# A change to a kernel

A Trainium2 kernel in Tile for eight cores. Each change is traced through the code before it is run; then its result is given, and at the end why.

## The inputs

From the reference program:

~~~python
kernel_name = 'mk_flamingo_gated_d1_seqx_r8_79acd5'
~~~

The reference program's inputs, by name, type and shape, before any split over the cores:

~~~text
x: bfloat16 [2, 512, 128]
ctx_1024: bfloat16 [2, 154, 128]
g_xattn: bfloat16 [1]
g_ffn: bfloat16 [1]
L0_xattn_Wq: bfloat16 [128, 128]
L0_xattn_Wk: bfloat16 [128, 128]
L0_xattn_Wv: bfloat16 [128, 128]
L0_xattn_Wo: bfloat16 [128, 128]
L0_ffn_Wr: bfloat16 [128, 8]
L0_ffn_W1: bfloat16 [8, 128, 512]
L0_ffn_b1: bfloat16 [8, 512]
L0_ffn_W2: bfloat16 [8, 512, 128]
L0_ffn_b2: bfloat16 [8, 128]
~~~

## The kernel

This version passes the check below.

~~~python
import numpy as np
import ml_dtypes
import concourse.bass as bass
import concourse.tile as tile
from concourse import mybir
from concourse.kernels.custom_comms.operand import DstId, remote_transfer
from concourse.libnrt import ArmIdentity, get_fabric
BF = mybir.dt.bfloat16
F32 = mybir.dt.float32
U32 = mybir.dt.uint32
U16 = mybir.dt.uint16
ACTF = mybir.ActivationFunctionType
ALU = mybir.AluOpType
AX = mybir.AxisListType
NEG = -1.0e30
BIG = 1.0e38
_ARMS = [ArmIdentity(k, n=128) for k in range(128)]
_PA = {a.logical: a.pa for a in _ARMS}
GROUPS = [list(range(8))]
def input_shard_spec():
    return {
        "x": ("core_a", ("core_b", "hbm"), None),
        "ctx_1024": ("core_a", None, None),
    }
def _pa(logical):
    return _PA[logical]
def _mask(src, dst):
    return get_fabric().get_dma_mask(src.rid, int(src.se_id), dst.rid, int(dst.se_id))
def _key_order():
    return np.array([2 * p + s for s in range(2) for p in range(77)])
def _token_order():
    return np.array([8 * p + t for t in range(8) for p in range(16)])
def _static_table():
    t = np.zeros((128, 525), np.float32)
    eye = np.eye(128, dtype=np.float32)
    t[:, 0:128] = -eye
    t[:, 128:256] = eye
    t[:, 256:384] = eye - 1.0 / 128.0
    tok = _token_order()
    t[:, 384:512] = tok[:, None] <= tok[None, :]
    for j in range(4):
        t[26 * j:26 * j + 26, 512 + j] = 1.0
    t[:, 516:524] = np.arange(8, dtype=np.float32)[None, :]
    root = np.sqrt(128.0 * 1e-5)
    t[:, 524] = root
    for row in (0, 1):
        col = t[:, 524].astype(ml_dtypes.bfloat16).astype(np.float64)
        t[:, 524] = col
        t[row, 524] += 128.0 * (root - col.mean())
    return t.astype(ml_dtypes.bfloat16)
def _core_table():
    order = _key_order()
    out = np.zeros((8, 128, 538), np.float32)
    for core in range(8):
        q = 128 * (core % 4) + np.arange(128)
        ok = order[None, :] <= q[:, None]
        m = np.where(ok, 0.0, NEG)
        out[core, :, 0:154] = m
        out[core, :, 154:282] = m[:, :128].T
        out[core, :, 282:410] = np.where(ok, BIG, 0.0)[:, :128].T
        out[core, 0:8, 410:538] = (np.arange(8) < core)[:, None]
    return out.astype(ml_dtypes.bfloat16)
def kernel(tc, ins, outs):
    nc = tc.nc
    out = outs[0]
    ET = mybir.EngineType
    stat_d = nc.inline_tensor(_static_table(), name="stat_tab")
    core_d = nc.inline_tensor(_core_table(), name="core_tab")
    with tc.sbuf_pool(name="sb", bufs=1) as sb, tc.psum_pool(name="ps", bufs=1) as ps:
        cnts = sb.tile([128, 16], BF, name="cnts")
        every = sb.tile([128, 8, 128], BF, name="every")
        nc.gpsimd.memset(every[:], 0.0)
        with tc.manual_schedule(engines={ET.PE, ET.DVE, ET.Activation, ET.SP, ET.Pool}):
            _body(tc, ins, out, sb, ps, stat_d, core_d, cnts, every)
def _body(tc, ins, out, sb, ps, stat_d, core_d, cnts, every):
    nc = tc.nc
    pe, dve, act, pool = nc.tensor, nc.vector, nc.scalar, nc.gpsimd
    x_in = ins["x"]
    ctx_in = ins["ctx_1024"]
    Wq, Wk, Wv, Wo = (ins["L0_xattn_" + n] for n in ("Wq", "Wk", "Wv", "Wo"))
    Wr, W1, b1, W2, b2 = (ins["L0_ffn_" + n] for n in ("Wr", "W1", "b1", "W2", "b2"))
    def sbt(shape, dt, name):
        return sb.tile(shape, dt, name=name)
    home = dict(ctxT_p=0, wkT_p=1, xcT_p=2, wqT_p=3, xT_p=7, rb1_p=5, kT_p=0, qr_p=1, s_p0=2, s_p1=3, s_p2=4,
                wvT_p=1, mix=1, t_p0=6, t_p1=5, t_p2=7, t_p3=6, t_p4=5, t_p5=0, t_p6=2, wo2_p=3,
                oA_p=7, oB_p=4, oT_p=6, xr_p=5, cnt_p=0, x1c_p=0, warm=7)
    for e, b in ((0, 2), (2, 3), (3, 7), (4, 4), (5, 6), (6, 1), (1, 5), (7, 0)):
        home["h_p%d" % e] = b
    def pst(shape, name, dt=F32, bank=None):
        bank = home[name] if bank is None else bank
        return ps.tile(shape, dt, name=name, tag="bank%d" % bank)
    def by_half(t):
        return t[:].rearrange("c (t p) -> c p t", p=16)
    def in_order(t):
        return t[:].rearrange("c (p t) -> c p t", p=16)
    x_sb = sbt([128, 128], BF, "x_sb")
    ctx_sb = sbt([77, 2, 128], BF, "ctx_sb")
    wq_sb = sbt([128, 128], BF, "wq_sb")
    wk_sb = sbt([128, 128], BF, "wk_sb")
    wv_sb = sbt([128, 128], BF, "wv_sb")
    wo_sb = sbt([128, 128], BF, "wo_sb")
    wr_sb = sbt([128, 8], BF, "wr_sb")
    w1_sb = sbt([128, 8, 512], BF, "w1_sb")
    w2_sb = sbt([128, 8, 4, 128], BF, "w2_sb")
    b1_sb = sbt([128, 8, 4], BF, "b1_sb")
    b2_sb = sbt([128, 128], BF, "b2_sb")
    g_sb = sbt([128, 2], BF, "g_sb")
    stat = sbt([128, 525], BF, "stat")
    core = sbt([128, 538], BF, "core")
    negI = stat[:, 0:128]
    eyecen = stat[:, 128:384]
    cen = stat[:, 256:384]
    triu = stat[:, 384:512]
    jmask = stat[0:104, 512:516]
    iota8 = stat[:, 516:524]
    epscol = stat[:, 524:525]
    maskq = core[:, 0:154]
    maskqr = core[:, 128:154]
    maskm = core[:, 154:282]
    maskmin = core[:, 282:410]
    gate = core[:, 410:538]
    act.preload_act_table(ACTF.Exp)
    pool.dma_start(out=ctx_sb[:], in_=ctx_in[0].rearrange("(p s) c -> p s c", s=2))
    nc.sync.dma_start(out=x_sb[:], in_=x_in[0])
    nc.sync.dma_start(out=wk_sb[:], in_=Wk[:, :])
    pid = act.partition_id()
    act.dma_start(out=core[:], in_=core_d[bass.ds(pid, 1), :, :].rearrange("a p f -> (a p) f"))
    nc.sync.dma_start(out=wq_sb[:], in_=Wq[:, :])
    nc.sync.dma_start(out=wv_sb[:], in_=Wv[:, :])
    nc.sync.dma_start(out=stat[:], in_=stat_d[:, :])
    nc.sync.dma_start(out=wo_sb[:], in_=Wo[:, :])
    nc.sync.dma_start(out=wr_sb[:], in_=Wr[:, :])
    nc.sync.dma_start(out=g_sb[:, 0:1], in_=ins["g_xattn"][0:1].unsqueeze(0).to_broadcast([128, 1]))
    nc.sync.dma_start(out=g_sb[:, 1:2], in_=ins["g_ffn"][0:1].unsqueeze(0).to_broadcast([128, 1]))
    nc.sync.dma_start(out=w1_sb[:], in_=W1.rearrange("e d f -> d e f"))
    nc.sync.dma_start(out=b1_sb[:], in_=b1.rearrange("e (p c) -> p e c", c=4))
    zero = sbt([128, 512], BF, "zero")
    dve.memset(zero[:].bitcast(F32), 0.0)
    st1 = sbt([128, 9], F32, "st1")
    dve.memset(st1[:, 6:8], 0.0)
    dve.memset(st1[:, 8:9], 128.0 * 1e-5)
    ident = sbt([128, 128], BF, "ident")
    pool.affine_select(out=ident[:], in_=zero[:, 0:128], compare_op=ALU.not_equal, fill=1.0, base=0,
                       pattern=[[-1, 128]], channel_multiplier=1)
    mhalf = sbt([128, 1], F32, "mhalf")
    pool.memset(mhalf[:], -0.5)
    hm0 = sbt([128, 16], F32, "hm0")
    pool.memset(hm0[:], 1.0)
    hm1 = sbt([128, 16], F32, "hm1")
    pool.affine_select(out=hm1[:], in_=hm0[:], compare_op=ALU.is_ge, fill=0.0, base=0,
                       pattern=[[-8, 16]], channel_multiplier=1)
    hm = sbt([128, 16], F32, "hm")
    pool.affine_select(out=hm[:], in_=hm1[:], compare_op=ALU.is_ge, fill=0.0, base=7,
                       pattern=[[8, 16]], channel_multiplier=-1)
    hd = sbt([128, 8], F32, "hd")
    pool.tensor_tensor(out=hd[:, 0:2], in0=hm[:, 8:10], in1=hm[:, 0:2], op=ALU.subtract)
    pool.tensor_copy(hd[:, 2:3], hm[:, 10:11])
    pool.tensor_tensor(out=hd[:, 3:8], in0=hm[:, 11:16], in1=hm[:, 2:7], op=ALU.subtract)
    krem = sbt([128, 4, 128], BF, "krem")
    pool.memset(krem[:, :, 104:128], 0.0)
    mxr = sbt([128, 4, 128], BF, "mxr")
    pool.memset(mxr[:, :, 104:128], 0.0)
    ones = sbt([128, 128], BF, "ones")
    dve.memset(ones[:], 1.0)
    inv = sbt([128, 128], BF, "inv")
    dve.memset(inv[:], 1.0 / 128.0)
    vaug = sbt([128, 16, 9], BF, "vaug")
    dve.memset(vaug[:, :, 8:9], 1.0)
    vrem = sbt([104, 16, 9], BF, "vrem")
    dve.memset(cnts[:], 0.0)
    qhi = sbt([128, 128], BF, "qhi")
    dve.memset(qhi[0:64, :], 0.0)
    wtb = sbt([128, 128], BF, "wtb")
    dve.memset(wtb[:], 0.0)
    dve.memset(b2_sb[:], 0.0)
    nc.sync.dma_start(out=b2_sb[0:16, :], in_=b2[:, :].unsqueeze(0).to_broadcast([2, 8, 128]))
    nc.sync.dma_start(out=w2_sb[:], in_=W2.rearrange("e (p c) d -> p e c d", c=4))
    warm = pst([128, 512], "warm")
    def fill(n, cols=512):
        for _ in range(n):
            pe.matmul(warm[:, 0:cols], zero[:, 0:128], zero[:, 0:cols], start=True, stop=True)
    s2 = pst([128, 3, 154], "s_p2")
    pe.matmul(s2[:], zero[:, 0:128], zero[:, 0:462].rearrange("p (h k) -> p h k", h=3), start=True, stop=False,
              skip_group_check=True)
    fill(3)
    fill(1, 256)
    fill(1, 64)
    dve.bn_stats(st1[:, 0:6], x_sb[:])
    mv1 = sbt([128, 2], F32, "mv1")
    dve.bn_aggr(mv1[:], st1[:])
    rstd1 = sbt([128, 1], BF, "rstd1")
    pool.tensor_tensor(out=rstd1[:], in0=mv1[:, 1:2], in1=mhalf[:], op=ALU.pow)
    xcen = sbt([128, 128], BF, "xcen")
    dve.tensor_scalar(out=xcen[:], in0=x_sb[:], scalar1=mv1[:, 0:1], scalar2=None, op0=ALU.subtract)
    wkT_p = pst([128, 128], "wkT_p", BF)
    pe.transpose(wkT_p[:], wk_sb[:], ident[:])
    wkT = sbt([128, 128], BF, "wkT")
    act.copy(wkT[:], wkT_p[:])
    ctxT_p = pst([128, 2, 78], "ctxT_p", BF)
    for s in range(2):
        pe.transpose(ctxT_p[:, s, 0:77], ctx_sb[:, s, :], ident[0:77, 0:77])
    ctxT = sbt([128, 154], BF, "ctxT")
    act.copy(ctxT[:].rearrange("p (s k) -> p s k", s=2), ctxT_p[:, :, 0:77])
    fill(1, 64)
    wqT_p = pst([128, 128], "wqT_p", BF)
    pe.transpose(wqT_p[:], wq_sb[:], ident[:])
    wqT = sbt([128, 128], BF, "wqT")
    act.copy(wqT[:], wqT_p[:])
    xcT_p = pst([128, 128], "xcT_p", BF)
    pe.transpose(xcT_p[:], xcen[:], ident[:])
    xcT = sbt([128, 128], BF, "xcT")
    dve.tensor_copy(xcT[:], xcT_p[:])
    rb1_p = pst([128, 128], "rb1_p")
    pe.matmul(rb1_p[:], rstd1[:].to_broadcast([128, 128]), ident[:], start=True, stop=True)
    rb1s = sbt([128, 128], F32, "rb1s")
    dve.tensor_copy(rb1s[:], rb1_p[:])
    kT_p = pst([128, 154], "kT_p")
    pe.matmul(kT_p[:], wkT[:], ctxT[:], start=True, stop=True)
    kT = sbt([128, 154], BF, "kT")
    act.copy(kT[:], kT_p[:])
    xT_p = pst([128, 128], "xT_p", BF)
    pe.transpose(xT_p[:], x_sb[:], ident[:])
    xT = sbt([128, 128], BF, "xT")
    dve.tensor_copy(by_half(xT), in_order(xT_p))
    hp = sbt([128, 8, 2], BF, "hp")
    pool.tensor_copy(hp[:], hm[:, 0:8].unsqueeze(2).to_broadcast([128, 8, 2]))
    ctxr = sbt([128, 4, 26], BF, "ctxr")
    pool.tensor_copy(ctxr[:], ctxT[:, 128:154].unsqueeze(1).to_broadcast([128, 4, 26]))
    jm = sbt([104, 16], F32, "jm")
    pool.affine_select(out=jm[:].rearrange("p (r j) -> p r j", r=4), in_=hm0[0:104, :].rearrange("p (r j) -> p r j", r=4),
                       compare_op=ALU.is_ge, fill=0.0, base=0, pattern=[[0, 4], [-26, 4]], channel_multiplier=1)
    pool.affine_select(out=vrem[:, :, 8:9].rearrange("p (r j) d -> p r (j d)", r=4),
                       in_=jm[:].rearrange("p (r j) -> p r j", r=4),
                       compare_op=ALU.is_ge, fill=0.0, base=25, pattern=[[0, 4], [26, 4]], channel_multiplier=-1)
    qr_p = pst([128, 128], "qr_p")
    pe.matmul(qr_p[:], wqT[:], xcT[:], start=True, stop=True)
    qT = sbt([128, 128], BF, "qT")
    seen = sbt([1, 10], F32, "seen")
    dve.tensor_tensor(out=qT[:], in0=qr_p[:], in1=rb1s[:], op=ALU.mult)
    kblk = sbt([128, 16, 154], BF, "kblk")
    def hcol(h):
        return hm[:, h:h + 1] if h < 8 else hd[:, h - 8:h - 7]
    def kheads(h, n):
        dve.tensor_tensor(
            out=kblk[:, h:h + n, :].rearrange("p h (a b) -> p h a b", b=2),
            in0=kT[:].rearrange("p (a b) -> p a b", b=2).unsqueeze(1).to_broadcast([128, n, 77, 2]),
            in1=hp[:, h:h + n, :].unsqueeze(2).to_broadcast([128, n, 77, 2]), op=ALU.mult)
    def kheada(h):
        act.activation(kblk[:, h, :], kT_p[:], ACTF.Copy, scale=hcol(h))
    kheads(1, 1)
    kheads(2, 3)
    kheads(5, 3)
    kheada(0)
    act.copy(s2[:], maskq.unsqueeze(1).to_broadcast([128, 3, 154]))
    kheada(8)
    kheada(9)
    kheada(10)
    def kheadp(h):
        pool.tensor_tensor(out=kblk[:, h, :], in0=kT[:], in1=hcol(h).to_broadcast([128, 154]), op=ALU.mult)
    for h in (12, 13, 14):
        kheadp(h)
    def kremc(r, n):
        pool.tensor_copy(krem[:, r:r + n, 0:104].rearrange("p r (j k) -> p r j k", j=4),
                         kblk[:, 4 * r:4 * r + 4 * n, 128:154].rearrange("p (r j) k -> p r j k", r=n))
    HEADS = ((0, 1), (2, 3, 4), (5, 6, 7), (8, 9, 10), (11, 12, 13), (14, 15), ())
    REST = ((2, 3), (3, 3), (6, 0), (6, 1))
    mx = sbt([128, 16], BF, "mx")
    scale = float(1.0 / np.sqrt(8.0))
    pm = sbt([128, 7, 4, 128], BF, "pm")
    s_ps, t_ps = {}, {}
    def smask(g, lo=0, n=3):
        if lo == 0:
            s_ps[g] = s_ps[g + 3] = pst([128, 3, 154], "s_p%d" % g)
        pe.matmul(s_ps[g][:, lo:lo + n, :], ident[:], maskq.unsqueeze(1).to_broadcast([128, n, 154]), start=(lo == 0),
                  stop=False, skip_group_check=True)
    def score(g, parts):
        h0, n = HEADS[g][0], len(HEADS[g])
        s_p = s_ps[g]
        lo = 0
        for m in parts:
            pe.matmul(s_p[:, lo:lo + m, :], qT[:], kblk[:, h0 + lo:h0 + lo + m, :], start=False, stop=(lo + m == n),
                      skip_group_check=True)
            lo += m
    def rowmax(g):
        h0, n = HEADS[g][0], len(HEADS[g])
        dve.tensor_reduce(out=mx[:, h0:h0 + n], in_=s_ps[g][:, 0:n, :], op=ALU.max, axis=AX.X)
    def mexp(eng, r, n=1):
        eng.tensor_tensor(
            out=mxr[:, r:r + n, 0:104].rearrange("p r (j k) -> p r j k", j=4),
            in0=mx[:, 4 * r:4 * r + 4 * n].rearrange("p (r j) -> p r j", r=n).unsqueeze(3).to_broadcast([128, n, 4, 26]),
            in1=maskqr.unsqueeze(1).unsqueeze(1).to_broadcast([128, n, 4, 26]), op=ALU.subtract)
    def tmask(g):
        t_ps[g] = pst([128, 4, 128], "t_p%d" % g)
        n = len(HEADS[g])
        pe.matmul(t_ps[g][:, 0:n, :], ident[:], maskm.unsqueeze(1).to_broadcast([128, n, 128]), start=True,
                  stop=False, skip_group_check=True)
    def tpre(g):
        masked = g in t_ps
        t_p = t_ps[g] if masked else pst([128, 4, 128], "t_p%d" % g)
        t_ps[g] = t_p
        q = qT if g < 3 else qhi
        for j, h in enumerate(HEADS[g]):
            pe.matmul(t_p[:, j, :], kblk[:, h, 0:128], q[:], start=(j == 0 and not masked), stop=False,
                      skip_group_check=True)
        for r, (b, j) in enumerate(REST):
            if b == g:
                pe.matmul(t_p[:, j, :], krem[:, r, :], qT[:] if r < 2 else qhi[:], start=(j == 0), stop=False,
                          skip_group_check=True)
    def tfin(g):
        t_p = t_ps[g]
        used = [mx[:, h:h + 1].to_broadcast([128, 128]) for h in HEADS[g]]
        used += [mxr[:, r, :] for r, (b, j) in enumerate(REST) if b == g]
        n = len(used)
        for j, m in enumerate(used):
            pe.matmul(t_p[:, j, :], m, negI, start=False, stop=(j == n - 1), skip_group_check=True)
        act.activation(pm[:, g, 0:n, :], t_p[:, 0:n, :], ACTF.Exp, scale=scale)
    def tmin(eng, g):
        n = len(HEADS[g])
        v = pm[:, g, 0:n, :].bitcast(U16)
        eng.tensor_tensor(out=v, in0=v, in1=maskmin.bitcast(U16).unsqueeze(1).to_broadcast([128, n, 128]), op=ALU.min)
    smask(0)
    smask(1, 0, 2)
    score(0, (1, 1))
    rowmax(0)
    smask(1, 2, 1)
    score(1, (1, 1, 1))
    rowmax(1)
    s_ps[2] = s_ps[5] = s2
    score(2, (3,))
    rowmax(2)
    kremc(0, 2)
    kheadp(11)
    mexp(pool, 0)
    kheadp(15)
    wvT_p = pst([128, 128], "wvT_p", BF)
    pe.transpose(wvT_p[:], wv_sb[:], ident[:])
    wvT = sbt([128, 128], BF, "wvT")
    act.copy(wvT[:], wvT_p[:])
    act.copy(qhi[64:128, :], qT[64:128, :])
    tmask(0)
    tpre(0)
    tfin(0)
    mix = pst([128, 280], "mix")
    v_p, vr_p, wrm_p = mix[:, 0:128], mix[0:104, 128:256], mix[:, 256:280]
    tpre(1)
    score(3, (3,))
    rowmax(3)
    tfin(1)
    wr_p = pst([128, 8], "wr_p", bank=0)
    pe.matmul(wr_p[:], cen, wr_sb[:], start=True, stop=True)
    wrf = sbt([128, 8], F32, "wrf")
    wrh = sbt([128, 16], BF, "wrh")
    act.copy(wrf[:], wr_p[:])
    act.copy(wrh[:, 0:8], wr_p[:])
    tpre(2)
    score(4, (3,))
    rowmax(4)
    mexp(pool, 1)
    kremc(2, 2)
    tg = sbt([128, 2], F32, "tg")
    act.activation(tg[:], g_sb[:], ACTF.Tanh)
    tfin(2)
    score(5, (2,))
    rowmax(5)
    tmin(pool, 1)
    tpre(3)
    tfin(3)
    pe.matmul(v_p, ctxT[:, 0:128], wvT[:], start=True, stop=True, skip_group_check=True)
    pe.matmul(vr_p, ctxr[:].rearrange("p j k -> p (j k)"), wvT[:], start=True, stop=True, skip_group_check=True)
    tpre(4)
    tfin(4)
    tmask(5)
    tpre(5)
    dve.tensor_copy(vaug[:, :, 0:8], v_p.rearrange("p (h d) -> p h d", h=16))
    mexp(dve, 2, 2)
    dve.tensor_tensor(out=vrem[:, :, 0:8].rearrange("p (r j) d -> p r j d", r=4),
                      in0=vr_p.rearrange("p (r j d) -> p r j d", r=4, j=4),
                      in1=jmask.unsqueeze(1).unsqueeze(3).to_broadcast([104, 4, 4, 8]), op=ALU.mult)
    tfin(5)
    tpre(6)
    tfin(6)
    wo2_p = pst([128, 256], "wo2_p")
    wo2 = sbt([128, 256], BF, "wo2")
    mf = sbt([128, 8], F32, "mf")
    tmin(pool, 2)
    pool.tensor_tensor(out=wrh[:, 8:16], in0=wrf[:], in1=wrh[:, 0:8], op=ALU.subtract)
    tmin(dve, 3)
    with tc.collective(replica_groups=GROUPS, shared_outs=[cnts[0:8, :], every[:]], sems=2) as cc:
        rc, rf = cc.sems
        slot = {h: (g, j) for g, hs in enumerate(HEADS) for j, h in enumerate(hs)}
        oA_p = pst([128, 8, 9], "oA_p")
        oB_p = pst([128, 8, 9], "oB_p")
        oT_p = pst([128, 128], "oT_p", BF)
        rs = sbt([128, 16], F32, "rs")
        o_n = sbt([128, 128], BF, "o_n")
        def weighted(o_p, base, lo, hi, order):
            for i, h in enumerate(order):
                g, j = slot[h]
                pe.matmul(o_p[:, h - base, :], pm[:, g, j, :], vaug[:, h, :], start=(i == 0), stop=False,
                          skip_group_check=True)
            for r in range(lo // 4, hi // 4):
                pe.matmul(o_p[:, 4 * r - base:4 * r - base + 4, :], pm[0:104, REST[r][0], REST[r][1], :], vrem[:, 4 * r:4 * r + 4, :],
                          start=False, stop=(r == hi // 4 - 1), skip_group_check=True)
        def recip(o_p, lo, hi):
            dve.reciprocal(rs[:, lo:hi].unsqueeze(2), o_p[:, :, 8:9])
        def norm(o_p, lo, hi):
            dve.tensor_tensor(
                out=o_n[:, 8 * lo:8 * hi].rearrange("p (h d) -> p h d", d=8), in0=o_p[:, :, 0:8],
                in1=rs[:, lo:hi].unsqueeze(2).to_broadcast([128, hi - lo, 8]), op=ALU.mult)
        xr_p = pst([128, 384], "xr_p")
        x1_p = xr_p[:, 256:384]
        xl_p = xr_p[:, 0:128]
        rb2_p = xr_p[:, 128:256]
        lg_p = wrm_p[:, 16:24]
        h_tiles, y_tiles = {}, {}
        def hstart(e):
            h_p = h_tiles[e] = pst([128, 4, 128], "h_p%d" % e)
            pe.matmul(h_p[:], ident[:], b1_sb[:, e, :].unsqueeze(2).to_broadcast([128, 4, 128]), start=True, stop=False)
        def ytile(es, bank):
            y_p = pst([128, len(es), 128], "y_p%d" % es[0], bank=bank)
            for i, e in enumerate(es):
                y_tiles[e] = y_p[:, i, :]
        weighted(oA_p, 0, 0, 8, range(8))
        tmin(dve, 4)
        recip(oA_p, 0, 8)
        pe.matmul(wo2_p[:], wo_sb[:], eyecen, start=True, stop=True)
        pe.matmul(wrm_p[:, 8:16], wo_sb[:], wrh[:, 0:8], start=True, stop=False, skip_group_check=True)
        pe.matmul(wrm_p[:, 8:16], wo_sb[:], wrh[:, 8:16], start=False, stop=True, skip_group_check=True)
        dve.tensor_scalar(out=mf[:], in0=wrm_p[:, 8:16], scalar1=tg[:, 0:1], scalar2=None, op0=ALU.mult)
        act.preload_act_table(ACTF.Gelu)
        norm(oA_p, 0, 8)
        weighted(oB_p, 8, 8, 16, (8, 9, 10, 14, 15, 11, 12, 13))
        mh = sbt([128, 16], BF, "mh")
        pool.tensor_copy(mh[:, 0:8], mf[:])
        pool.tensor_tensor(out=mh[:, 8:16], in0=mf[:], in1=mh[:, 0:8], op=ALU.subtract)
        pe.matmul(xl_p, cen, xT[:], start=True, stop=False, skip_group_check=True)
        recip(oB_p, 8, 16)
        norm(oB_p, 8, 16)
        dve.tensor_scalar(out=wo2[:], in0=wo2_p[:], scalar1=tg[:, 0:1], scalar2=None, op0=ALU.mult)
        x1c_p = pst([128, 129], "x1c_p")
        pe.matmul(x1c_p[:, 0:128], xT[:], cen, start=True, stop=False, skip_group_check=True)
        pe.matmul(x1c_p[:, 128:129], inv[:], epscol, start=False, stop=False, skip_group_check=True)
        hstart(0)
        hstart(3)
        pe.transpose(oT_p[:], o_n[:], ident[:])
        oT = sbt([128, 128], BF, "oT")
        dve.tensor_copy(by_half(oT), in_order(oT_p))
        pe.matmul(lg_p, xT[:], wrh[:, 0:8], start=True, stop=False, skip_group_check=True)
        pe.matmul(lg_p, xT[:], wrh[:, 8:16], start=False, stop=False, skip_group_check=True)
        pe.matmul(x1_p, xT[:], ident[:], start=False, stop=False, skip_group_check=True)
        hstart(4)
        pe.matmul(x1c_p[:, 0:128], oT[:], wo2[:, 128:256], start=False, stop=True, skip_group_check=True)
        pe.matmul(lg_p, oT[:], mh[:, 0:8], start=False, stop=False, skip_group_check=True)
        pe.matmul(lg_p, oT[:], mh[:, 8:16], start=False, stop=True, skip_group_check=True)
        pe.matmul(xl_p, wo2[:, 128:256], oT[:], start=False, stop=False, skip_group_check=True)
        pe.matmul(x1_p, oT[:], wo2[:, 0:128], start=False, stop=True, skip_group_check=True)
        sq = sbt([128, 129], F32, "sq")
        var2 = sbt([128, 1], F32, "var2")
        act.activation(sq[:], x1c_p[:], ACTF.Square, scale=float(1.0 / np.sqrt(128.0)), accum_out=var2[:])
        rstd2 = sbt([128, 1], BF, "rstd2")
        pool.tensor_tensor(out=rstd2[:], in0=var2[:], in1=mhalf[:], op=ALU.pow)
        top = sbt([128, 8], F32, "top")
        dve.max(top[:], lg_p)
        idx = sbt([128, 8], U32, "idx")
        dve.max_index(idx[:], top[:], lg_p)
        oh = sbt([128, 2, 8], BF, "oh")
        dve.tensor_tensor(
            out=oh[:], in0=iota8.unsqueeze(1).to_broadcast([128, 2, 8]),
            in1=idx[:, 0:2].unsqueeze(2).to_broadcast([128, 2, 8]), op=ALU.is_equal)
        ohf = oh[:].rearrange("p k e -> p (k e)")
        xl = sbt([128, 128], F32, "xl")
        act.copy(xl[:], xl_p)
        x1 = sbt([128, 128], F32, "x1")
        act.copy(x1[:], x1_p)
        hstart(2)
        hstart(5)
        cnt_p = pst([128, 16], "cnt_p")
        pe.matmul(cnt_p[:], ones[:], ohf, start=True, stop=True)
        hstart(6)
        cnt = sbt([1, 16], BF, "cnt")
        act.copy(cnt[:], cnt_p[0:1, :])
        gap = sbt([128, 1], F32, "gap")
        dve.tensor_tensor(out=gap[:], in0=top[:, 0:1], in1=top[:, 1:2], op=ALU.subtract)
        pe.matmul(rb2_p, rstd2[:].to_broadcast([128, 128]), ident[:], start=True, stop=True, skip_group_check=True)
        hstart(7)
        gap2 = sbt([128, 1], F32, "gap2")
        dve.scalar_tensor_tensor(out=gap2[:], in0=gap[:], scalar=0.5, in1=rstd2[:], op0=ALU.mult, op1=ALU.mult)
        th = sbt([128, 1], F32, "th")
        act.activation(th[:], gap2[:], ACTF.Tanh)
        x2T = sbt([128, 128], BF, "x2T")
        dve.tensor_tensor(out=x2T[:], in0=rb2_p, in1=xl[:], op=ALU.mult)
        hT = sbt([128, 8, 4, 128], BF, "hT")
        def hmain(e):
            if e == 1:
                h_tiles[e] = pst([128, 4, 128], "h_p%d" % e)
            h_p = h_tiles[e]
            for c in range(4):
                pe.matmul(h_p[:, c, :], w1_sb[:, e, c:512:4], x2T[:], start=(e == 1), stop=(e == 1 or c == 3))
        def gelu(e):
            act.activation(hT[:, e], h_tiles[e][:] if e != 1 else hb[:], ACTF.Gelu)
        def ymain(e):
            for c in range(4):
                pe.matmul(y_tiles[e], hT[:, e, c, :], w2_sb[:, e, c, :], start=(c == 0), stop=(c == 3),
                          skip_group_check=True)
        hmain(0)
        gelu(0)
        hmain(1)
        tv = sbt([128, 2], F32, "tv")
        dve.tensor_scalar(out=tv[:, 0:1], in0=th[:], scalar1=0.5, scalar2=0.5, op0=ALU.mult, op1=ALU.add)
        dve.tensor_scalar(out=tv[:, 1:2], in0=th[:], scalar1=-0.5, scalar2=0.5, op0=ALU.mult, op1=ALU.add)
        ohw = sbt([128, 2, 8], F32, "ohw")
        dve.scalar_tensor_tensor(
            out=ohw[:], in0=oh[:], scalar=tg[:, 1:2],
            in1=tv[:].unsqueeze(2).to_broadcast([128, 2, 8]), op0=ALU.mult, op1=ALU.mult)
        hb = sbt([128, 4, 128], F32, "hb")
        dve.tensor_tensor(out=hb[:], in0=h_tiles[1][:], in1=b1_sb[:, 1, :].unsqueeze(2).to_broadcast([128, 4, 128]),
                          op=ALU.add)
        inc = cc.remote_dma_broadcast_einops(cnts[0:8, :], cnt[:], remote_sem=rc, repeat="R p f -> S (R p) f")
        cc.wait_inc(rc, inc, acquire=[cnts[0:8, :]])
        hmain(2)
        gelu(2)
        gelu(1)
        hmain(3)
        gelu(3)
        wk2 = sbt([128, 2, 8], F32, "wk2")
        rk_p = pst([128, 16], "rk_p", bank=2)
        pe.matmul(rk_p[:], triu, ohf, start=True, stop=False, skip_group_check=True)
        pe.matmul(rk_p[:], gate, cnts[:], start=False, stop=True, skip_group_check=True)
        for t in (wtb[:, 0:16], wk2[:]):
            dve.scalar_tensor_tensor(
                out=t if len(t.shape) == 3 else t.rearrange("p (k e) -> p k e", k=2),
                in0=rk_p[:].rearrange("p (k e) -> p k e", k=2), scalar=160.0, in1=ohw[:], op0=ALU.is_le, op1=ALU.mult)
        wt = sbt([128, 8], F32, "wt")
        dve.tensor_tensor(out=wt[:], in0=wk2[:, 0, :], in1=wk2[:, 1, :], op=ALU.add)
        hmain(4)
        gelu(4)
        ytile((0, 1), 5)
        def ypart(e, cs):
            for c in cs:
                pe.matmul(y_tiles[e], hT[:, e, c, :], w2_sb[:, e, c, :], start=(c == 0), stop=(c == 3),
                          skip_group_check=True)
        def comb(e, acc):
            dve.tensor_copy(seen[:, e:e + 1], y_tiles[e][0:1, 0:1])
            nxt = sbt([128, 128], F32 if e < 7 else BF, "acc%d" % e)
            dve.scalar_tensor_tensor(out=nxt[:], in0=y_tiles[e], scalar=wt[:, e:e + 1], in1=acc, op0=ALU.mult,
                                     op1=ALU.add)
            return nxt[:]
        ypart(0, (0, 1))
        wtT_p = pst([128, 128], "wtT_p", BF, bank=2)
        pe.transpose(wtT_p[:], wtb[:], ident[:])
        wtT = sbt([128, 128], BF, "wtT")
        dve.tensor_copy(wtT[:], wtT_p[:])
        ypart(0, (2, 3))
        sc = comb(0, x1[:])
        ytile((2,), 3)
        ymain(2)
        sc = comb(2, sc)
        wb_p = pst([128, 128], "wb_p", bank=2)
        pe.matmul(wb_p[:], wtT[:], b2_sb[:], start=True, stop=True, skip_group_check=True)
        hmain(5)
        gelu(5)
        dve.tensor_copy(seen[:, 8:9], wb_p[0:1, 0:1])
        base = sbt([128, 128], F32, "base")
        dve.tensor_tensor(out=base[:], in0=wb_p[:], in1=sc, op=ALU.add)
        ymain(1)
        sc = comb(1, base[:])
        hmain(6)
        gelu(6)
        ytile((3,), 7)
        ymain(3)
        sc = comb(3, sc)
        ytile((4,), 4)
        ymain(4)
        sc = comb(4, sc)
        hmain(7)
        gelu(7)
        for e, b in ((5, 3), (6, 5), (7, 2)):
            ytile((e,), b)
            ymain(e)
            sc = comb(e, sc)
        for arm in tc.SwitchCoreId([mybir.EngineType.Pool], n=128):
            rank = arm.logical % 8
            home = _pa(arm.logical - rank)
            engines = _mask(arm.pa, home)
            bits = [b for b in range(16) if engines >> b & 1]
            per = len(bits) // 8
            cc.remote_dma_fused([
                remote_transfer(
                    dst_ids=[DstId(rid=home.rid, pnc=home.pnc)],
                    dma_engine_mask=sum(1 << b for b in bits[t::8]),
                    remote_sem=rf.sem, src=sc[16 * t:16 * t + 16, :],
                    dst=every[16 * rank:16 * rank + 16, t, :])
                for t in range(8)])
            if rank == 0:
                total = sum(bin(_mask(_pa(arm.logical + r), home)).count("1") for r in range(8))
                cc.wait_inc(rf, total, acquire=[every[:]])
    flat = out[:, :, :].flatten().rearrange("(p f) -> p f", p=128)
    nc.sync.dma_start(out=flat, in_=every[:].rearrange("p t f -> p (t f)"))
~~~

## The check

Each version is built for the chip and then run in the instruction-level simulator with its race detector on. The run must end, and the outputs must be finite and agree with the reference within bounds. A version can fail by a data race, a semaphore race, a deadlock, NaN or inf, wrong values, a read of memory that it has not written, or a refusal by the build. The simulator fills memory that was never written with NaN and refuses most reads of bytes that still belong to an earlier tile. Tile gives a tile its slot at its first write; tiles of one tag take their slots in the order in which the code first writes them, while other ready work may be reordered; a deadlock over slots is found when the kernel is built. The race detector takes semaphore waits and drains, with what follows from them, as order. Queue order serves between TensorE's matmuls and transposes, except in the row-tile case below; on another engine it does not order a compute instruction's write after an earlier compute instruction's read, whatever the distance. It also counts as data races, when nothing orders them, two engines on one PSUM bank and 32-partition quadrant, reads included; two matmuls from different row tiles of one tiling mode into one bank and quadrant; and two Pool instructions in which different Q7 cores both read or both write the same 16 partitions, the cores being counted from each operand's start partition. A wait on an engine's compute instruction covers its earlier compute instructions. Most reads of SBUF or PSUM bytes last written under another tensor's name are refused, padding included.

## Change 1, to the kernel above

~~~diff
--- before.py
+++ after.py
@@ -3,8 +3,6 @@
 import concourse.bass as bass
 import concourse.tile as tile
 from concourse import mybir
-from concourse.kernels.custom_comms.operand import DstId, remote_transfer
-from concourse.libnrt import ArmIdentity, get_fabric
 BF = mybir.dt.bfloat16
 F32 = mybir.dt.float32
 U32 = mybir.dt.uint32
@@ -14,18 +12,13 @@
 AX = mybir.AxisListType
 NEG = -1.0e30
 BIG = 1.0e38
-_ARMS = [ArmIdentity(k, n=128) for k in range(128)]
-_PA = {a.logical: a.pa for a in _ARMS}
+PIECES = ((0, 2), (2, 3), (5, 3))
 GROUPS = [list(range(8))]
 def input_shard_spec():
     return {
         "x": ("core_a", ("core_b", "hbm"), None),
         "ctx_1024": ("core_a", None, None),
     }
-def _pa(logical):
-    return _PA[logical]
-def _mask(src, dst):
-    return get_fabric().get_dma_mask(src.rid, int(src.se_id), dst.rid, int(dst.se_id))
 def _key_order():
     return np.array([2 * p + s for s in range(2) for p in range(77)])
 def _token_order():
@@ -68,8 +61,7 @@
     core_d = nc.inline_tensor(_core_table(), name="core_tab")
     with tc.sbuf_pool(name="sb", bufs=1) as sb, tc.psum_pool(name="ps", bufs=1) as ps:
         cnts = sb.tile([128, 16], BF, name="cnts")
-        every = sb.tile([128, 8, 128], BF, name="every")
-        nc.gpsimd.memset(every[:], 0.0)
+        every = [sb.tile([128, n, 128], BF, name="every%d" % h) for h, (_, n) in enumerate(PIECES)]
         with tc.manual_schedule(engines={ET.PE, ET.DVE, ET.Activation, ET.SP, ET.Pool}):
             _body(tc, ins, out, sb, ps, stat_d, core_d, cnts, every)
 def _body(tc, ins, out, sb, ps, stat_d, core_d, cnts, every):
@@ -385,8 +377,8 @@
     tmin(pool, 2)
     pool.tensor_tensor(out=wrh[:, 8:16], in0=wrf[:], in1=wrh[:, 0:8], op=ALU.subtract)
     tmin(dve, 3)
-    with tc.collective(replica_groups=GROUPS, shared_outs=[cnts[0:8, :], every[:]], sems=2) as cc:
-        rc, rf = cc.sems
+    with tc.collective(replica_groups=GROUPS, shared_outs=[cnts[0:8, :]] + [t[:] for t in every], sems=1 + len(every)) as cc:
+        rc, rf = cc.sems[0], cc.sems[1:]
         slot = {h: (g, j) for g, hs in enumerate(HEADS) for j, h in enumerate(hs)}
         oA_p = pst([128, 8, 9], "oA_p")
         oB_p = pst([128, 8, 9], "oB_p")
@@ -578,21 +570,12 @@
             ytile((e,), b)
             ymain(e)
             sc = comb(e, sc)
-        for arm in tc.SwitchCoreId([mybir.EngineType.Pool], n=128):
-            rank = arm.logical % 8
-            home = _pa(arm.logical - rank)
-            engines = _mask(arm.pa, home)
-            bits = [b for b in range(16) if engines >> b & 1]
-            per = len(bits) // 8
-            cc.remote_dma_fused([
-                remote_transfer(
-                    dst_ids=[DstId(rid=home.rid, pnc=home.pnc)],
-                    dma_engine_mask=sum(1 << b for b in bits[t::8]),
-                    remote_sem=rf.sem, src=sc[16 * t:16 * t + 16, :],
-                    dst=every[16 * rank:16 * rank + 16, t, :])
-                for t in range(8)])
-            if rank == 0:
-                total = sum(bin(_mask(_pa(arm.logical + r), home)).count("1") for r in range(8))
-                cc.wait_inc(rf, total, acquire=[every[:]])
-    flat = out[:, :, :].flatten().rearrange("(p f) -> p f", p=128)
-    nc.sync.dma_start(out=flat, in_=every[:].rearrange("p t f -> p (t f)"))
+        incs = [cc.remote_dma_broadcast_einops(every[h][:], sc[16 * t:16 * t + 16 * n, :], remote_sem=rf[h],
+                                                repeat="R (t p) f -> S (R p) t f", sizes={"t": n})
+                for h, (t, n) in enumerate(PIECES)]
+        for h in range(len(PIECES)):
+            cc.wait_inc(rf[h], incs[h], acquire=[every[h][:]])
+    rows = out[:, :, :].flatten().rearrange("(p f) -> p f", p=128)
+    for h, (t, n) in enumerate(PIECES):
+        (nc.scalar if h % 2 else nc.sync).dma_start(
+            out=rows[:, 128 * t:128 * (t + n)], in_=every[h][:].rearrange("p t f -> p (t f)"))
~~~

### Trace

1. The diff in order.
   - Imports and the helpers `_ARMS`, `_PA`, `_pa` and `_mask` go. `PIECES = ((0, 2), (2, 3), (5, 3))` arrives.
   - `every` becomes a list of three SBUF tiles `[128, n, 128]` in BF, n = 2, 3, 3. The gpsimd memset goes.
   - `tc.collective` shares `cnts[0:8, :]` plus three tiles, with four semaphores: `rc` is `cc.sems[0]`, `rf` is the other three.
   - The `SwitchCoreId` block, with its fused transfers and rank-0 wait, is replaced by three broadcasts and three waits on every core.
   - One output DMA becomes three, from SP, ACT and SP. No PSUM bank or pool tag changes.

2. Removed names. `_pa`, `_mask`, `DstId`, `remote_transfer` and `get_fabric` were used only in the helpers and the removed arm block. `every` is otherwise only passed through `_body`, and its remaining uses treat it as a list. The local `home` keeps its PSUM dictionary; its rebinding disappears with the block. No stale name remains.

3. Space. The old tile took 8·128·2 = 2048 bytes per partition. The new ones take 512, 768 and 768 bytes, again 2048. Each is already a multiple of 128 bytes, and the names `every0`, `every1`, `every2` differ, so no slot is shared.

4. Which bytes are sent? `sc` after the last `comb` is `acc7`, a BF tile `[128, 128]`, since `F32 if e < 7 else BF` gives BF at e = 7, which is the last of 5, 6, 7. Source and destination are both BF, so no cast occurs.
   - h = 0: `sc[0:32, :]`, t = 2, hence p = 16.
   - h = 1: `sc[32:80, :]`, 48 rows, t = 3, p = 16.
   - h = 2: `sc[80:128, :]`, 48 rows, t = 3, p = 16.
   The pieces tile the 128 rows exactly. A start at partition 80 belongs to a DMA operand, so compute-engine quadrant starts do not bear on it.

5. Where do they land? With R = 8 ranks, `(R p)` is 8·16 = 128 partitions. Rank 3, piece 1, row 32 + 16·1 + 5 lands at partition 53, t index 1, which is global t = 3. The removed code put `sc[16*t:16*t+16]` at `every[16*rank:16*rank+16, t, :]`: row 53 is t = 3, p = 5, partition 16·3 + 5 = 53. The mapping is the same.

6. Could the split `(t p)` on the source mis-address? The Trainium skill's DMA page warns that an SBUF-side pattern whose non-leading dimension steps whole partitions goes wrong in the DGE, and advises separate DMAs. If the helper emitted one source pattern ordered p, t, f, t would step 16 partitions outside dim 0. The kernel does not hand-build that pattern: it passes a plain slice `sc[16 * t:16 * t + 16 * n, :]` and names t explicitly through `sizes={"t": n}`. How the helper lowers it is not printed, so a fault cannot be drawn from these lines. It remains the riskiest access.

7. Are all bytes of `every` written before the output reads them? The memset is gone. Under the old code ranks 1 to 7 received nothing and still stored the tile, which is what the memset supplied. Now each of 8 sources writes its 16 partitions, all n t indices and all 128 columns to the S destinations. For h = 0 that is 8·16·2·128 = 32768 elements, the whole of `every0`; h = 1 and 2 give 49152 each, again whole. Whether S includes the sender itself cannot be seen from the `cnts` use, because `gate` is `np.arange(8) < core` and excludes the own row. The pattern, however, names every R for every S without an exception, so the own block is covered as written.

8. Can a peer's write arrive before the receiving tile is ready? Tiles are declared in `shared_outs` at the collective's entry, and no local write or earlier read of `every0..2` exists now. The removed memset therefore leaves no local write to race with an arriving one. Nothing else occupies these bytes earlier, as the tiles have their own names in a `bufs=1` pool.

9. Semaphores. Four are requested and four used: `rc` with `inc` once, and `rf[0]`, `rf[1]`, `rf[2]` each with one broadcast per core. The skill's DMA page warns that two DMAs in flight sharing one semaphore let a wait pass early; here each piece has its own, so an increment for piece 2 cannot meet the wait for piece 0. Each wait uses the value `incs[h]` that its own broadcast returned, in the form already used for `inc`.

10. Deadlock? All three broadcasts are issued in the list comprehension before the first `wait_inc`. Every core runs the same straight code, so no core waits before it has sent. An earlier cross-core wait is `rc`, whose sends read `cnt`. No cycle appears.

11. Is `sc` complete when sent? It is written by DVE in `comb(7, ...)`. The broadcasts read the tile through its ordinary name, so Tile places the data dependency on that DVE instruction. `acc7` is not written again, so reading three slices later is safe.

12. Outputs. `rows` is `[128, 1024]`: columns 0:256, 256:640, 640:1024. They are disjoint and complete. `every[h][:].rearrange("p t f -> p (t f)")` has 256, 384 and 384 columns, matching. Each read follows the `acquire` on its own tile. A load or store from ACT is a legal HWDGE issue, and `core` was already loaded from that queue. Partition p·8 + t ordering equals the old flat layout.

13. Values on the other cores. Ranks 1 to 7 formerly stored zeros and now store the full result. Rank 0's content is unchanged. How the outputs of the eight cores are compared is not printed; a full replica on each is the natural reading of a reference output.

14. Weighing. Shapes, coverage, semaphore separation and output columns close. The riskiest new access is the partition-split source of the einops broadcast, whose lowering is unseen; the explicit `sizes={"t": n}` and the step 5 mapping support it. The forecast is that this version should pass, with a build refusal or a mis-addressed transfer as the residual risks.

Verdict before the run: it passes the check (chance of passing: 80 in 100).

### Result

The version passed the check.

## Why change 1 passed

A near version failed with a data race:

~~~text
concourse.bass_interp.WorkerRaceCondition: Worker process crashed during simulation: 1 (exit code 1)
Worker 1 raised bass_rust.RaceCondition: Multi-core race on every_101: prior op issued by core 0, current op issued by core 4 (detected on core 0)
WRITE(every_101) without proper synchronization with prior op WRITE(every_101) which is core 0 Pool instruction #36, but this WRITE is only synchronized with core 0 Pool instructions through #35.
Prior Instruction I-393 :  PL Memset wait:S[DMAHOSTGEN0_88]>=16 out=[dt.bfloat16@every_101_set:[[1024, 128], [1, 1024]]] mode=Const constant=0  update:S[Pool_88]++1 layer=timed_kernel
[cut]
~~~

From that version to this one (the hunks that bear on the fault; 3 others are left out):

~~~diff
--- before.py
+++ after.py
@@ -69,5 +62,5 @@
     with tc.sbuf_pool(name="sb", bufs=1) as sb, tc.psum_pool(name="ps", bufs=1) as ps:
         cnts = sb.tile([128, 16], BF, name="cnts")
-        every = sb.tile([128, 8, 128], BF, name="every")
+        every = [sb.tile([128, n, 128], BF, name="every%d" % h) for h, (_, n) in enumerate(PIECES)]
         with tc.manual_schedule(engines={ET.PE, ET.DVE, ET.Activation, ET.SP, ET.Pool}):
             _body(tc, ins, out, sb, ps, stat_d, core_d, cnts, every)
@@ -385,5 +378,5 @@
     pool.tensor_tensor(out=wrh[:, 8:16], in0=wrf[:], in1=wrh[:, 0:8], op=ALU.subtract)
     tmin(dve, 3)
-    with tc.collective(replica_groups=GROUPS, shared_outs=[cnts[0:8, :], every[:]], sems=3) as cc:
+    with tc.collective(replica_groups=GROUPS, shared_outs=[cnts[0:8, :]] + [t[:] for t in every], sems=1 + len(every)) as cc:
         rc, rf = cc.sems[0], cc.sems[1:]
         slot = {h: (g, j) for g, hs in enumerate(HEADS) for j, h in enumerate(hs)}
@@ -433,5 +426,4 @@
         pool.tensor_copy(mh[:, 0:8], mf[:])
         pool.tensor_tensor(out=mh[:, 8:16], in0=mf[:], in1=mh[:, 0:8], op=ALU.subtract)
-        pool.memset(every[:], 0.0)
         pe.matmul(xl_p, cen, xT[:], start=True, stop=False, skip_group_check=True)
         recip(oB_p, 8, 16)
@@ -579,22 +571,11 @@
             ymain(e)
             sc = comb(e, sc)
-        for arm in tc.SwitchCoreId([mybir.EngineType.Pool], n=128):
-            rank = arm.logical % 8
-            home = _pa(arm.logical - rank)
-            engines = _mask(arm.pa, home)
-            bits = [b for b in range(16) if engines >> b & 1]
-            per = len(bits) // 8
-            cc.remote_dma_fused([
-                remote_transfer(
-                    dst_ids=[DstId(rid=home.rid, pnc=home.pnc)],
-                    dma_engine_mask=sum(1 << b for b in bits[t::8]),
-                    remote_sem=rf[rank // 4].sem, src=sc[16 * t:16 * t + 16, :],
-                    dst=every[16 * rank:16 * rank + 16, t, :])
-                for t in range(8)])
-            if rank == 0:
-                for b in range(2):
-                    total = sum(_mask(_pa(arm.logical + r), home).bit_count() for r in range(4 * b, 4 * b + 4))
-                    cc.wait_inc(rf[b], total, acquire=[every[64 * b:64 * b + 64]])
-    for b in range(2):
-        nc.sync.dma_start(out=out[b].flatten().rearrange("(p f) -> p f", p=64),
-                          in_=every[64 * b:64 * b + 64].rearrange("p t f -> p (t f)"))
+        incs = [cc.remote_dma_broadcast_einops(every[h][:], sc[16 * t:16 * t + 16 * n, :], remote_sem=rf[h],
+                                                repeat="R (t p) f -> S (R p) t f", sizes={"t": n})
+                for h, (t, n) in enumerate(PIECES)]
+        for h in range(len(PIECES)):
+            cc.wait_inc(rf[h], incs[h], acquire=[every[h][:]])
+    rows = out[:, :, :].flatten().rearrange("(p f) -> p f", p=128)
+    for h, (t, n) in enumerate(PIECES):
+        (nc.scalar if h % 2 else nc.sync).dma_start(
+            out=rows[:, 128 * t:128 * (t + n)], in_=every[h][:].rearrange("p t f -> p (t f)"))
~~~

The riskiest point is a peer's push landing in a destination that the receiving core itself still writes. Here no local write exists. `every` is three tiles with no memset, and each is filled by `repeat="R (t p) f -> S (R p) t f"`: 8 ranks of 16 partitions, all n slices, so 32768, 49152 and 49152 elements. Every byte the output DMAs read is pushed, and `acquire=[every[h][:]]` holds those DMAs until the count of that tile's own semaphore has landed. Pushes add 2 per sender to every receiver, the own core included.

The near version kept one `every` and wrote `pool.memset(every[:], 0.0)` after `tc.collective` was entered. Its message pairs that memset, core 0 Pool instruction #36 (`constant=0`, 1024 elements on 128 partitions), with a WRITE by core 4 that is synchronized only through #35. So the sender's permission did not cover the memset; likely it is taken at collective entry, which the printed lines do not show. In the starting kernel `nc.gpsimd.memset(every[:], 0.0)` stood before the collective, which protected it. The deciding rule comes from the message: a remote write must be ordered after the receiver's own earlier write. Behaviour on a chip: not run.

The trace in hindsight. The forecast was right. Steps 7 and 8 decided it: full coverage makes the memset needless, and no local write remains for a push to meet. Recounts agree: 512 + 768 + 768 = 2048 bytes, row 53 to partition 53, t = 3. Step 10 reaches a sound end but leans on issue order before `wait_inc`; that call by default executes nothing and holds later accesses of the `acquire` buffers, here the output DMAs. Steps 6 and 13 rested on the unprinted helper lowering and output comparison. The pass settles the lowering for the simulator, and shows only that a full result on every core is accepted: the starting kernel, which stored zeros on ranks 1 to 7, passes too, so step 13's reading that each core needs a full replica is not borne out. Step 7's doubt about the own block closes by the count: eight senders of 2 give 16 per receiver.

To carry over. When a buffer receives remote pushes, check whether the receiving core writes it after entering the collective. If an initialising memset is removed, count that the pushes cover every byte later read on every core.
